# A change to a kernel

A Trainium2 kernel in Tile for eight cores. Each change is traced through the code before it is run; then its result is given, and at the end why.

## The inputs

From the reference program:

~~~python
kernel_name = 'mk_seq_postln_d1_jaxref_r8_49c361'
_drawn_inputs = setup_float32
def setup_float32(seed: int=0):
    np.random.seed(seed)
    _w = jnp.asarray
    def _L0_attn_setup():
        import jax, jax.numpy as jnp
        import numpy as np
        N_HEAD = 16
        N_EMBED = 256
        N_BLOCK = 256
        THETA = 10000.0
        def _rope_cos_sin(n_head, head_dim):
            freqs = THETA ** (-(jnp.arange(0, head_dim, 2, dtype=jnp.float32) / head_dim))
            t = jnp.arange(n_head, dtype=jnp.float32)
            ang = jnp.outer(t, freqs)
            return (jnp.cos(ang)[None, :, None, :], jnp.sin(ang)[None, :, None, :])
        def _apply_rope(x, cos, sin):
            B, H, T, hd = x.shape
            xp = x.reshape(B, H, T, hd // 2, 2)
            a, b = (xp[..., 0], xp[..., 1])
            out = jnp.stack([a * cos - b * sin, a * sin + b * cos], axis=-1)
            return out.reshape(B, H, T, hd)
        key = jax.random.key(0)
        ks = jax.random.split(key, 5)
        E = N_EMBED
        x = jax.random.normal(ks[0], (2, 256, E), dtype=jnp.float32)
        s = 1.0 / np.sqrt(E)
        w_attn = jax.random.normal(ks[1], (E, 3 * E), dtype=jnp.float32) * s
        b_attn = jnp.zeros((3 * E,), dtype=jnp.float32)
        w_proj = jax.random.normal(ks[2], (E, E), dtype=jnp.float32) * s
        b_proj = jnp.zeros((E,), dtype=jnp.float32)
        return {'x': x, 'w_attn': w_attn, 'b_attn': b_attn, 'w_proj': w_proj, 'b_proj': b_proj}
    _L0_attn_in = _L0_attn_setup()
    def _L0_ffn_setup():
        import jax, jax.numpy as jnp
        import numpy as np
        D_MODEL = 256
        FFN = 512
        N_EXPERTS = 8
        TOP_K = 2
        key = jax.random.key(0)
        k1, k2, k3, k4 = jax.random.split(key, 4)
        scale = 0.02
        hidden_states = jax.random.normal(k1, (4, 128, D_MODEL), dtype=jnp.float32)
        router_w = jax.random.normal(k2, (N_EXPERTS, D_MODEL), dtype=jnp.float32) * scale
        ws = jax.random.normal(k3, (N_EXPERTS, 2 * FFN, D_MODEL), dtype=jnp.float32) * scale
        w2s = jax.random.normal(k4, (N_EXPERTS, D_MODEL, FFN), dtype=jnp.float32) * scale
        return {'hidden_states': hidden_states, 'router_w': router_w, 'ws': ws, 'w2s': w2s}
    _L0_ffn_in = _L0_ffn_setup()
    _d = {'L0_attn_x': _L0_attn_in['x'], 'L0_attn_w_attn': _L0_attn_in['w_attn'], 'L0_attn_b_attn': _L0_attn_in['b_attn'], 'L0_attn_w_proj': _L0_attn_in['w_proj'], 'L0_attn_b_proj': _L0_attn_in['b_proj'], 'L0_ffn_router_w': _L0_ffn_in['router_w'], 'L0_ffn_ws': _L0_ffn_in['ws'], 'L0_ffn_w2s': _L0_ffn_in['w2s']}
    _x0 = _d['L0_attn_x']
    _d['L0_attn_x'] = jax.random.normal(jax.random.fold_in(jax.random.key(0), 1), (4, 512, 256), dtype=_x0.dtype)
    del _x0
    return _d
def setup_float32(seed=0):
    import zlib
    import numpy as np
    out = dict(_drawn_inputs(seed))
    spreads = {'L0_attn_b_attn': (0.0, 0.751), 'L0_attn_b_proj': (0.0, 0.1)}
    factors = {'L0_ffn_router_w': 3.812, 'L0_ffn_ws': 3.319, 'L0_ffn_w2s': 3.322}
    for name, (base, spread) in spreads.items():
        noise = np.random.default_rng([zlib.crc32(name.encode()), seed]).standard_normal(out[name].shape)
        drawn = base * np.exp(spread * noise) if base else spread * noise
        out[name] = jnp.asarray(drawn.astype(out[name].dtype))
    for name, factor in factors.items():
        out[name] = (out[name] * factor).astype(out[name].dtype)
    return out
def setup_inputs():
    return {k: jnp.asarray(v).astype(jnp.bfloat16) for k, v in setup_float32(0).items()}
~~~

## The kernel

This version passes the check below. Parts that the changes do not touch are left out, as marked.

~~~python
from contextlib import ExitStack
import concourse.bass as bass
from concourse import mybir
BF = mybir.dt.bfloat16
FH = mybir.dt.float16
F32 = mybir.dt.float32
U32 = mybir.dt.uint32
I32 = mybir.dt.int32
ALU = mybir.AluOpType
AX = mybir.AxisListType
ACTF = mybir.ActivationFunctionType
NEG = -1.0e30
EPS = 1e-5
LIM2 = 75.0 * 75.0
H, HD, E, D, T, CAP = 16, 16, 8, 256, 512, 64
# ... lines 16 to 27 left out
class Banks:
    def __init__(self, pool, banks):
        self.pool, self.banks, self.n = pool, banks, 0
    def tile(self, shape, dtype, name, tag=None):
        bank = self.banks[self.n % len(self.banks)]
        self.n += 1
        return self.pool.tile(shape, dtype, name=f"{name}_b{bank}_{self.n}", offset=2048 * bank)
def safe_path(nc, ins, pools, g, res):
    const, work, psS, psM, psO = pools
    x, w_attn, b_attn = ins["L0_attn_x"], ins["L0_attn_w_attn"], ins["L0_attn_b_attn"]
    id_b, ones, brow, wp, rw_sb = g["id_b"], g["ones"], g["brow"], g["wp"], g["rw_sb"]
    wsT, w2T, mhalf, wa = g["wsT"], g["w2T"], g["mhalf"], g["wa"]
    x_sb = const.tile([128, 4, D], BF, name="x_sb")
    h_sp = g["h_sp"]
    for pos, blk in enumerate((h_sp, 1 - h_sp, 3 - h_sp, 2 + h_sp)):
# ... lines 43 to 81 left out
    h_v = g["h_v"]
# ... lines 83 to 92 left out
    xT = const.tile([128, 2, T], BF, name="xT_s")
    for pos in range(4):
        p = psM.tile([128, 2, 128], BF, name="pm", tag="pm")
        for k in range(2):
            nc.tensor.transpose(p[:, k, :], x_sb[:, pos, k * 128:(k + 1) * 128], id_b[:])
        nc.vector.tensor_copy(xT[:, :, pos * 128:(pos + 1) * 128], p[:])
    kT = const.tile([128, 4, T], BF, name="kT_s")
    qT = const.tile([128, 4, 2, 128], BF, name="qT_s")
    xq = xT[:].rearrange("p k (s two t) -> p k s two t", s=2, two=2)
    for c in range(4):
        p = psM.tile([128, T], F32, name="pm", tag="pm")
# ... lines 104 to 106 left out
        nc.vector.tensor_copy(kT[:, c, :], p[:])
# ... lines 108 to 112 left out
    v = const.tile([128, 4, H, 17], BF, name="v_s")
    nc.vector.memset(v[:], 16.0)
    for pos in range(4):
        p = psM.tile([128, H, HD], F32, name="pm", tag="pm")
        for k in range(2):
            nc.tensor.matmul(p[:], xT[:, k, pos * 128:(pos + 1) * 128], wa[:, k, 2 * D:3 * D],
                             start=k == 0, stop=False)
        nc.tensor.matmul(p[:], ones[:], brow[:, 2 * D:3 * D], start=False, stop=True)
        nc.vector.tensor_copy(v[:, pos, :, 0:HD], p[:])
    def attention(s):
        n = 2 * (s + 1)
        diag = 2 * s
        negm = work.tile([128, H, 32], BF, name="negm", tag="negm")
        nc.vector.memset(negm[:], 0.0)
        qa = work.tile([128, 4, 128], BF, name="qa", tag="qa")
        o = psO.tile([128, H, 17], F32, name="po", tag="po")
        for c in range(4):
            for half in range(2):
                p = psS.tile([128, 2, 512], F32, name="ps", tag="ps")
                for jj in range(2):
                    r = slice(32 * (2 * half + jj), 32 * (2 * half + jj) + 32)
                    nc.tensor.matmul(p[:, jj, 0:n * 128], qT[r, c, s, :], kT[r, c, 0:n * 128],
# ... lines 135 to 139 left out
                nc.vector.tensor_reduce(negm[:, hh:hh + 2, 16:17], p[:, :, 0:n * 128], axis=AX.X,
# ... lines 141 to 143 left out
            nc.vector.tensor_tensor(qa[:, c, :], p[:], qT[:, c, s, :], op=ALU.add)
        for c in range(4):
            for half in range(2):
                p = psS.tile([128, 2, 512], F32, name="ps", tag="ps")
                for b in range(n):
                    for jj in range(2):
                        r = slice(32 * (2 * half + jj), 32 * (2 * half + jj) + 32)
                        nc.tensor.matmul(p[:, jj, b * 128:(b + 1) * 128], kT[r, c, b * 128:(b + 1) * 128],
                                         qa[r, c, :], start=True, stop=True)
                hh = 4 * c + 2 * half
                pT = work.tile([128, 2, 4, 128], BF, name="pT_s", tag="pT_s")
                nc.scalar.activation(pT[:, :, 0:n, :].rearrange("p h b q -> p h (b q)"), p[:, :, 0:n * 128], ACTF.Exp)
                nc.gpsimd.affine_select(out=pT[:, :, diag, :], in_=pT[:, :, diag, :],
                                        pattern=[[0, 2], [1, 128]], base=0, channel_multiplier=-1,
                                        compare_op=ALU.is_ge, fill=0.0)
                for jj in range(2):
                    for b in range(n):
                        nc.tensor.matmul(o[:, hh + jj, :], pT[:, jj, b, :], v[:, b, hh + jj, :],
                                         start=b == 0, stop=b == n - 1)
        rec = work.tile([128, H, 1], F32, name="rec_s", tag="rec_s")
        nc.vector.reciprocal(rec[:], o[:, :, 16:17])
        on = work.tile([128, H, HD], BF, name="on_s", tag="on_s")
        nc.vector.tensor_tensor(on[:], o[:, :, 0:HD], rec[:].to_broadcast([128, H, HD]), op=ALU.mult)
        oT = work.tile([128, 2, 128], BF, name="oT_s", tag="oT_s")
# ... lines 168 to 173 left out
        nc.tensor.matmul(y[:], ones[:], brow[:, 3 * D:4 * D], start=False, stop=False)
# ... lines 175 to 179 left out
    comb = const.tile([128, 2, E], F32, name="comb_s")
    acc = const.tile([128, 2, D], F32, name="acc_s")
    def post(s, y):
        layernorm(nc, work, x2[:, s, :], y[:], mhalf)
# ... lines 184 to 186 left out
        x2f = work.tile([128, 2, 128], F32, name="x2f_s", tag="x2f_s")
        nc.vector.tensor_copy(x2T[:, :, s, :], p[:])
        nc.vector.tensor_copy(x2f[:], p[:])
        lg = psM.tile([128, E], F32, name="pm", tag="pm")
        for k in range(2):
            nc.tensor.matmul(lg[:], x2f[:, k, :], rwT[:, k, :], start=k == 0, stop=k == 1)
        ls = work.tile([128, E], F32, name="ls_s", tag="ls_s")
        nc.vector.tensor_copy(ls[:], lg[:])
        top = work.tile([128, 8], F32, name="top_s", tag="top_s")
        idx = work.tile([128, 8], U32, name="idx_s", tag="idx_s")
        idf = work.tile([128, 2], F32, name="idf_s", tag="idf_s")
        nc.vector.max_with_indices(top[:], idx[:], ls[:])
        nc.vector.tensor_copy(idf[:], idx[:, 0:2])
        dl = work.tile([128, 1], F32, name="dl_s", tag="dl_s")
        w = work.tile([128, 2], F32, name="w_s", tag="w_s")
        nc.vector.tensor_tensor(dl[:], top[:, 0:1], top[:, 1:2], op=ALU.subtract)
        nc.scalar.activation(dl[:], dl[:], ACTF.Tanh, scale=0.5)
        nc.vector.tensor_scalar(w[:, 0:1], dl[:], 0.5, 0.5, op0=ALU.mult, op1=ALU.add)
        nc.vector.tensor_scalar(w[:, 1:2], dl[:], -0.5, 0.5, op0=ALU.mult, op1=ALU.add)
        c2 = work.tile([128, E], F32, name="c2_s", tag="c2_s")
        nc.vector.tensor_scalar(comb[:, s, :], iota8[:], idf[:, 0:1], w[:, 0:1], op0=ALU.is_equal, op1=ALU.mult)
        nc.vector.tensor_scalar(c2[:], iota8[:], idf[:, 1:2], w[:, 1:2], op0=ALU.is_equal, op1=ALU.mult)
        nc.vector.tensor_tensor(comb[:, s, :], comb[:, s, :], c2[:], op=ALU.add)
    def moe(e, s):
        p = psS.tile([128, 2, 4, 128], F32, name="ps", tag="ps")
        for gu in range(2):
            for i in range(4):
                for k in range(2):
                    nc.tensor.matmul(p[:, gu, i, :], wsT(e, k, 4 * gu + i),
                                     x2T[:, k, s, :], start=k == 0, stop=k == 1)
        sg = work.tile([128, 4, 128], BF, name="sg_s", tag="sg_s")
        nc.scalar.activation(sg[:], p[:, 0], ACTF.Silu)
        hT = work.tile([128, 4, 128], BF, name="hT_s", tag="hT_s")
        nc.vector.tensor_tensor(hT[:], p[:, 1], sg[:], op=ALU.mult)
        y = psO.tile([128, D], F32, name="po", tag="po")
        for i in range(4):
            nc.tensor.matmul(y[:], hT[:, i, :], w2T(e, i), start=i == 0, stop=i == 3)
        prev = x2[:, s, :] if e == 0 else acc[:, s, :]
        nc.vector.scalar_tensor_tensor(acc[:, s, :], y[:], comb[:, s, e:e + 1], prev, op0=ALU.mult, op1=ALU.add)
    for s in range(2):
        post(s, attention(s))
    for s in range(2):
        for e in range(E):
            moe(e, s)
    for s in range(2):
        layernorm(nc, work, res[:, s, :], acc[:, s, :], mhalf)
def kernel(tc, ins, outs):
# ... lines 234 to 239 left out
    with ExitStack() as st:
        const = st.enter_context(tc.sbuf_pool(name="const", bufs=1))
        work = st.enter_context(tc.sbuf_pool(name="work", bufs=2))
        big = st.enter_context(tc.sbuf_pool(name="big", bufs=4))
        psum = st.enter_context(tc.psum_pool(name="psum", bufs=1))
        st.enter_context(tc.manual_schedule())
        def bank(b, shape, dtype, name):
            return psum.tile(shape, dtype, name=name, offset=2048 * b)
        x_nat = const.tile([128, 4, D], BF, name="x_nat")
        nc.sync.dma_start(out=x_nat[:], in_=x[0].rearrange("(n p) d -> p n d", p=128))
# ... lines 250 to 253 left out
        rw_sb = const.tile([E, D], BF, name="rw_sb")
        nc.sync.dma_start(out=rw_sb[:], in_=rw[:, :])
# ... lines 256 to 262 left out
        bp = const.tile([128, 1, D], BF, name="bp")
        nc.scalar.dma_start(out=bv[:, 0], in_=b_attn[2 * D:3 * D].partition_broadcast(128))
        nc.scalar.dma_start(out=bp[:, 0], in_=b_proj[:].partition_broadcast(128))
# ... lines 266 to 274 left out
        warm = const.tile([128, 512], BF, name="warm")
        nc.vector.memset(warm[:], 0.0)
# ... lines 277 to 280 left out
        ind2 = ind[:].rearrange("p a b -> p (a b)")
        mhalf = const.tile([128, 1], F32, name="mhalf")
        nc.vector.memset(mhalf[:], -0.5)
        h_v = nc.vector.snap(nc.vector.partition_id() % 2)
        ones = const.tile([128, 128], BF, name="ones")
        nc.vector.memset(ones[:], 1.0)
        tri = const.tile([128, 128], BF, name="tri")
        nc.vector.memset(tri[:], 1.0)
        v = const.tile([128, 5, H, 17], FH, name="v")
# ... lines 290 to 292 left out
        nc.vector.memset(lim[:, 0:8], float(CAP) + 0.5)
        nc.vector.memset(lim[:, 8:10], -127.5)
        nc.vector.memset(lim[:, 10:11], 256.5)
        tiny = const.tile([128, 1], F32, name="tiny")
        nc.scalar.activation(tiny[:], mhalf[:], ACTF.Exp)
        nc.gpsimd.affine_select(out=id_b[:], in_=id_b[:], pattern=[[-1, 128]], base=0,
                                channel_multiplier=1, compare_op=ALU.is_equal, fill=0.0)
        par_i = const.tile([128, 1], I32, name="par_i")
        nc.gpsimd.iota(par_i[:], pattern=[[0, 1]], base=0, channel_multiplier=1)
        nc.gpsimd.affine_select(out=ind[:], in_=ind[:], pattern=[[-16, 8], [0, 16]], base=0,
                                channel_multiplier=1, compare_op=ALU.is_ge, fill=0.0)
        nc.gpsimd.affine_select(out=ind[:], in_=ind[:], pattern=[[16, 8], [0, 16]], base=15,
                                channel_multiplier=-1, compare_op=ALU.is_ge, fill=0.0)
        id_h = const.tile([128, 128], FH, name="id_h")
        nc.gpsimd.tensor_copy(id_h[:], id_b[:])
        nc.gpsimd.affine_select(out=tri[:], in_=tri[:], pattern=[[1, 128]], base=-1,
                                channel_multiplier=-1, compare_op=ALU.is_ge, fill=0.0)
        iom = const.tile([128, CAP], BF, name="iom")
        nc.gpsimd.iota(iom[:], pattern=[[1, CAP]], base=-128, channel_multiplier=0,
                       allow_small_or_imprecise_dtypes=True)
        brx = const.tile([128, 2, E], FH, name="brx")
        nc.gpsimd.memset(brx[:], 0.0)
        wpx = const.tile([128, 2, D + E], FH, name="wpx")
        nc.gpsimd.tensor_copy(wpx[:, :, 0:D], wp[:])
        d0 = bank(0, [128, 512], F32, "d0")
        for i in range(7):
            nc.tensor.matmul(d0[:], warm[:, 0:128], warm[:], start=True, stop=True)
        meo = const.tile([128, 2], F32, name="meo")
        nc.vector.tensor_scalar(par_i[:], par_i[:], 16, None, op0=ALU.bitwise_and)
        nc.vector.tensor_scalar(meo[:, 0:1], par_i[:], 8, None, op0=ALU.is_lt)
        nc.vector.tensor_scalar(meo[:, 1:2], par_i[:], 8, None, op0=ALU.is_gt)
        xT = const.tile([128, 2, T], BF, name="xT")
        px = [bank(6 + i, [128, 2, 2, 128], BF, f"px{i}") for i in range(2)]
        for n in range(4):
            for k in range(2):
                nc.tensor.transpose(px[n // 2][:, n % 2, k, :], x_nat[:, n, k * 128:(k + 1) * 128], id_b[:])
        for pos, blk in enumerate((h_v, 1 - h_v, 1 - h_v, h_v)):
            src = px[pos // 2][:, bass.ds(blk, 1)].rearrange("p o k t -> p (o k) t")
# ... lines 331 to 355 stand in the diff
                    nc.tensor.matmul(pq[s][:, c, :], wa[:, k, 128 * c:128 * (c + 1)],
                                     xT[:, k, 256 * s:256 * s + 128], start=k == 0, stop=False)
                nc.tensor.matmul(pq[s][:, c, :], brow[:, 128 * c:128 * (c + 1)], ones[:], start=False, stop=True)
        def k_proj(c):
            for k in range(2):
                nc.tensor.matmul(pk[c][:], wa[:, k, D + 128 * c:D + 128 * (c + 1)], xT[:, k, :],
                                 start=k == 0, stop=k == 1)
        def v_proj(pv, half):
            for i in range(2):
                pos = 2 * half + i
                for k in range(2):
                    nc.tensor.matmul(pv[:, i], xT[:, k, pos * 128:(pos + 1) * 128], wa[:, k, 2 * D:3 * D],
                                     start=k == 0, stop=k == 1)
        def v_out(pv, half):
            nc.vector.tensor_tensor(v[:, 2 * half:2 * half + 2, :, 0:HD], pv[:],
                                    bv[:].rearrange("p o (h d) -> p o h d", h=H).to_broadcast([128, 2, H, HD]),
                                    op=ALU.add)
        def bound(s):
# ... lines 374 to 385 stand in the diff
            t, kap, qap, dests, diag, s = rounds[r_no]
            p = bank(2 * (r_no % 2), [128, 2, 2, 2, 128], F32, f"ps{r_no}")
            for c in range(2):
                for jj in range(2):
                    r = slice(32 * (2 * t + jj), 32 * (2 * t + jj) + 32)
# ... lines 391 to 399 stand in the diff
                                        channel_multiplier=-1, compare_op=ALU.is_ge, fill=0.0)
            return pT
        def pv_acc(r_no, pT):
            t, kap, qap, dests, diag, _ = rounds[r_no]
            for c in range(2):
                for jj in range(2):
                    for e in range(2):
                        hh = 8 * c + 4 * t + 2 * jj + e
                        for s, vap in dests:
                            nc.tensor.matmul(o[s][:, hh, :], pT[:, jj, c, e, :], vap[:, hh, :],
                                             start=not begun[s], stop=True, skip_group_check=True)
                            begun[s] = True
        def q_of(s):
            return lambda r, c: qz[r, s, c]
        def k_of(pos):
            return lambda r, c: kT[r, c, pos * 128:(pos + 1) * 128]
        kvar = const.tile([128, 2, 128], FH, name="kvar")
        qvar = const.tile([128, 1, 512], FH, name="qvar")
        qvar4 = qvar[:].rearrange("p o (c e t) -> p (o c) e t", c=2, e=2)
# ... lines 419 to 475 stand in the diff
        x2h = [const.tile([128, D], FH, name=f"x2h{s}") for s in range(2)]
        frow = const.tile([1, 2, 11], F32, name="frow")
        xg = [const.tile([128, 2, E, CAP], FH, name=f"xg{s}") for s in range(2)]
        wT = [const.tile([128, 4, 128], FH, name=f"wT{s}") for s in range(2)]
        sel = [const.tile([128, E, CAP], BF, name=f"sel{s}") for s in range(2)]
        sw = [const.tile([128, E, CAP], FH, name=f"sw{s}") for s in range(2)]
        on = [const.tile([128, H, HD], FH, name=f"on{s}") for s in range(2)]
        top = [const.tile([128, 8], F32, name=f"top{s}") for s in range(2)]
        rs = [const.tile([128, 1], F32, name=f"rs{s}") for s in range(2)]
        dl = [const.tile([128, 1], F32, name=f"dl{s}") for s in range(2)]
        m1 = [const.tile([128, E], F32, name=f"m1{s}") for s in range(2)]
# ... lines 487 to 499 stand in the diff
            nc.vector.tensor_copy(rwcT[:], p[:])
        def r3():
            p = bank(4, [128, 2], F32, "pbp")
            for j in range(2):
                nc.tensor.matmul(p[:, j:j + 1], brow[:, 3 * D + 128 * j:3 * D + 128 * (j + 1)], ones[:, 0:1],
                                 start=True, stop=True)
            nc.vector.tensor_copy(bpT[:], p[:])
            p = bank(5, [128, 2, E], F32, "pwx")
            for k in range(2):
                for g in range(2):
                    for j in range(2):
                        nc.tensor.matmul(p[:, k, :], wpT[:, j, k * 128:(k + 1) * 128], rwcT[:, g, j, :],
                                         start=g + j == 0, stop=g + j == 2)
            nc.vector.tensor_copy(wpx[:, :, D:D + E], p[:])
        def r4():
            p = bank(4, [1, E], F32, "pbx")
# ... lines 516 to 519 left out
            nc.vector.tensor_tensor(brx[0:1, 1, :], p[:], brx[0:1, 0, :], op=ALU.subtract)
        def y_pre(s, b):
            y[s] = bank(b, [128, D + E], F32, f"y{s}")
            nc.tensor.matmul(y[s][:, 0:D], id_h[:], xb[:, s, :], start=True, stop=True)
            for g in range(2):
                for k in range(2):
                    nc.tensor.matmul(y[s][:, D:D + E], xT[:, k, 256 * s:256 * s + 128], rwcT[:, g, k, :],
                                     start=False, stop=True, skip_group_check=True)
                nc.tensor.matmul(y[s][:, D:D + E], ones[:], brx[:, g, :], start=False, stop=True,
                                 skip_group_check=True)
        def c1_norm(s):
            rec = work.tile([128, H, 1], F32, name="rec", tag="rec")
            nc.vector.reciprocal(rec[:], o[s][:, :, 16:17])
            nc.vector.tensor_tensor(on[s][:], o[s][:, :, 0:HD], rec[:].to_broadcast([128, H, HD]), op=ALU.mult)
        def c2_transpose(s, b):
            p = bank(b, [128, 2, 128], FH, f"po{s}")
            for k in range(2):
                nc.tensor.transpose(p[:, k, :], on[s][:, 8 * k:8 * k + 8, :], id_h[:])
            oT[s] = work.tile([128, 2, 128], FH, name="oT", tag="oT")
            nc.vector.tensor_copy(oT[s][:], p[:])
        def c3_proj(s):
# ... lines 541 to 551 stand in the diff
            rk = bank(b, [128, E], F32, f"rk{s}")
            nc.tensor.matmul(rk[:], tri[:], mx[s][:, 0:8], start=True, stop=True)
            pos = work.tile([128, E], BF, name="pos", tag="pos")
            nc.vector.scalar_tensor_tensor(pos[:], mx[s][:, 0:8], -128.0, rk[:], op0=ALU.mult, op1=ALU.add)
            for hf in range(2):
                es = slice(4 * hf, 4 * hf + 4)
                nc.vector.tensor_tensor(sel[s][:, es], pos[:, es].unsqueeze(2).to_broadcast([128, 4, CAP]),
                                        iom[:].unsqueeze(1).to_broadcast([128, 4, CAP]), op=ALU.is_equal)
            nc.vector.tensor_scalar(x2h[s][:], y[s][:, 0:D], mv[s][:, 0:1], rs[s][:], op0=ALU.subtract, op1=ALU.mult)
# ... lines 561 to 578 stand in the diff
            nc.vector.tensor_scalar(cw1[:], m1[s][:], th[:], None, op0=ALU.mult)
            cw = work.tile([128, E], FH, name="cw", tag="cw")
            nc.vector.scalar_tensor_tensor(cw[:], mx[s][:, 0:8], wl[:], cw1[:], op0=ALU.mult, op1=ALU.add)
            nc.gpsimd.tensor_tensor(sw[s][:], sel[s][:], cw[:].unsqueeze(2).to_broadcast([128, E, CAP]), op=ALU.mult)
        def c7_flag(s, b):
            cn = bank(b, [1, 10], F32, f"cn{s}")
            nc.tensor.matmul(cn[:], ones[:, 0:1], mx[s][:], start=True, stop=True)
            nc.vector.tensor_copy(frow[:, s, 0:8], cn[:, 0:8])
            nc.vector.tensor_scalar(frow[:, s, 8:10], cn[:, 8:10], -1.0, None, op0=ALU.mult)
            nc.vector.tensor_reduce(frow[:, s, 10:11], cn[:, 0:8], axis=AX.X, op=ALU.add)
        def c8_weights(s, b):
            p = bank(b, [128, 4, 128], FH, f"pw{s}")
            for q in range(4):
                nc.tensor.transpose(p[:, q, :], sw[s][:, 2 * q:2 * q + 2, :], id_h[:])
            nc.scalar.copy(wT[s][:], p[:])
        hTs, pes = {}, {}
        def gu(s, e, b):
            p = bank(b, [128, 2, 4, CAP], F32, f"pe{s}{e}")
            for g in range(2):
                for i in range(4):
                    for k in range(2):
# ... lines 600 to 632 stand in the diff
                ps[r + 2] = qk(r + 2)
            if mid:
                mid()
            if r and rounds[r - 1][4]:
                pv_acc(r - 1, pTs[r - 1])
# ... lines 638 to 715 stand in the diff
        combine(1, 3, accB)
        flag = nc.values_load(bad[0:1, 0:1], min_val=0, max_val=1)
        h_sp = nc.sync.snap(nc.sync.partition_id() % 2)
        with tc.If(flag > 0, preferred_fallthrough_block=False):
# ... lines 720 to 726 stand in the diff
        ov = out[:, :, :].rearrange("b (k p) f -> k p b f", p=128)
        with tc.collective(replica_groups=[list(range(8))], shared_outs=[a[:] for a in allo], sems=2) as cc:
            for s in range(2):
                if s == 1:
                    layernorm(nc, work, fin[1][:], accB[:], mhalf)
                cc.remote_dma_broadcast_einops(allo[s][:], fin[s][:], remote_sem=cc.sems[s], repeat="R p f -> S p R f")
            for s in range(2):
                cc.wait_inc(cc.sems[s], 16, acquire=[allo[s][:]])
        for s in range(2):
            av = allo[s][:].rearrange("p (b h) f -> h p b f", h=2)
            for hh in range(2):
                blk = hh if s == 0 else 3 - hh
                (nc.sync if s == 0 or hh == 0 else nc.scalar).dma_start(out=ov[blk], in_=av[hh])
~~~

## The check

Each version is built for the chip and then run in the instruction-level simulator with its race detector on. The run must end, and the outputs must be finite and agree with the reference within bounds. A version can fail by a data race, a semaphore race, a deadlock, NaN or inf, wrong values, a read of memory that it has not written, or a refusal by the build. The simulator fills memory that was never written with NaN and refuses most reads of bytes that still belong to an earlier tile. Tile gives a tile its slot at its first write; tiles of one tag take their slots in the order in which the code first writes them, while other ready work may be reordered; a deadlock over slots is found when the kernel is built. The race detector takes semaphore waits and drains, with what follows from them, as order. Queue order serves between TensorE's matmuls and transposes, except in the row-tile case below; on another engine it does not order a compute instruction's write after an earlier compute instruction's read, whatever the distance. It also counts as data races, when nothing orders them, two engines on one PSUM bank and 32-partition quadrant, reads included; two matmuls from different row tiles of one tiling mode into one bank and quadrant; and two Pool instructions in which different Q7 cores both read or both write the same 16 partitions, the cores being counted from each operand's start partition. A wait on an engine's compute instruction covers its earlier compute instructions. Most reads of SBUF or PSUM bytes last written under another tensor's name are refused, padding included.

## Change 1, to the kernel above

~~~diff
--- before.py
+++ after.py
@@ -331,25 +331,27 @@
             nc.vector.tensor_copy(xT[:, :, pos * 128:(pos + 1) * 128], src)
         rst = const.tile([E, 6], F32, name="rst")
         rmv = const.tile([E, 2], F32, name="rmv")
-        nc.vector.bn_stats(rst[:], rw_sb[:])
-        nc.vector.bn_aggr(rmv[:], rst[:])
         rwc = const.tile([E, 2, D], FH, name="rwc")
         rwf = const.tile([E, D], F32, name="rwf")
-        nc.gpsimd.tensor_scalar(rwf[:], rw_sb[:], rmv[:, 0:1], None, op0=ALU.subtract)
-        nc.gpsimd.tensor_copy(rwc[:, 0, :], rwf[:])
-        nc.gpsimd.tensor_tensor(rwc[:, 1, :], rwf[:], rwc[:, 0, :], op=ALU.subtract)
+        def r0():
+            nc.vector.bn_stats(rst[:], rw_sb[:])
+            nc.vector.bn_aggr(rmv[:], rst[:])
+            nc.gpsimd.tensor_scalar(rwf[:], rw_sb[:], rmv[:, 0:1], None, op0=ALU.subtract)
+            nc.gpsimd.tensor_copy(rwc[:, 0, :], rwf[:])
+            nc.gpsimd.tensor_tensor(rwc[:, 1, :], rwf[:], rwc[:, 0, :], op=ALU.subtract)
         mx = [const.tile([128, 10], BF, name=f"mx{s}") for s in range(2)]
         qz = const.tile([128, 2, 2, 2, 128], FH, name="qz")
         kT = const.tile([128, 2, T], FH, name="kT")
         sqk = const.tile([128, 2, T], BF, name="sqk")
         km2 = const.tile([128, 2], F32, name="km2")
         qm2 = const.tile([128, 2, 2], F32, name="qm2")
-        pq = [bank(4, [128, 2, 128], F32, "pq0"), bank(7, [128, 2, 128], F32, "pq1")]
-        pqn = [bank(5, [128, 2, 128], F32, "pqn0"), bank(6, [128, 2, 128], F32, "pqn1")]
-        pk = [bank(0, [128, T], F32, "pk0"), bank(2, [128, T], F32, "pk1")]
-        pkn = [bank(1, [128, T], F32, "pkn0"), bank(3, [128, T], F32, "pkn1")]
+        pq = [bank(0, [128, 2, 128], F32, "pq0"), bank(4, [128, 2, 128], F32, "pq1")]
+        pqn = [bank(1, [128, 2, 128], F32, "pqn0"), bank(5, [128, 2, 128], F32, "pqn1")]
+        pk = [bank(6, [128, T], F32, "pk0"), bank(7, [128, T], F32, "pk1")]
+        pkn = [bank(2, [128, T], F32, "pkn0"), bank(3, [128, T], F32, "pkn1")]
         sqq = [const.tile([128, 2, 128], BF, name=f"sqq{s}") for s in range(2)]
-        sc = const.tile([128, 2], F32, name="sc")
+        sc = const.tile([128, 1], F32, name="sc")
+        ok = const.tile([128, 2], F32, name="ok")
         def q_proj(s):
             for c in range(2):
                 for k in range(2):
@@ -374,12 +376,6 @@
             for c in range(2):
                 nc.vector.tensor_scalar(mx[s][:, 8 + c:9 + c], km2[:, c:c + 1], qm2[:, s, c:c + 1], LIM2,
                                         op0=ALU.mult, op1=ALU.is_le)
-        def scale(s, b):
-            cnt = bank(b, [128, 1], F32, f"cnt{s}")
-            terms = [(i, c) for i in range(s + 1) for c in range(2)]
-            for n, (i, c) in enumerate(terms):
-                nc.tensor.matmul(cnt[:], ones[:], mx[i][:, 8 + c:9 + c], start=n == 0, stop=n == len(terms) - 1)
-            nc.vector.tensor_scalar(sc[:, s:s + 1], cnt[:], 256.0 * (s + 1) - 0.5, None, op0=ALU.is_gt)
         rounds = []
         begun = [False, False]
         def qk(r_no):
@@ -391,9 +387,8 @@
                     nc.tensor.matmul(p[:, jj, c], kap(r, c), qap(r, c), start=True, stop=True)
             return p
         def ex(r_no, p):
-            s = rounds[r_no][5]
             pT = big.tile([128, 2, 2, 2, 128], BF, name="pT", tag="pT")
-            nc.scalar.activation(pT[:], p[:], ACTF.Exp, scale=sc[:, s:s + 1])
+            nc.scalar.activation(pT[:], p[:], ACTF.Exp, scale=sc[:] if rounds[r_no][5] else 1.0)
             if rounds[r_no][4]:
                 pf = pT[:].rearrange("p a b e q -> p (a b e) q")
                 nc.gpsimd.affine_select(out=pf, in_=pf, pattern=[[0, 8], [1, 128]], base=0,
@@ -419,57 +414,65 @@
         vvar = const.tile([128, 2, H * 17], FH, name="vvar")
         vvar4 = vvar[:].rearrange("p s (h d) -> p s h d", h=H)
         var = [(t, lambda r, c: kvar[r, c], lambda r, c: qvar4[r, c],
-                [(0, vvar4[:, 0]), (1, vvar4[:, 1])], False, 1) for t in range(2)]
-        dgB = [(t, k_of(2), q_of(1), [(1, v[:, 2])], True, 1) for t in range(2)]
+                [(0, vvar4[:, 0]), (1, vvar4[:, 1])], False, False) for t in range(2)]
+        dgB = [(t, k_of(2), q_of(1), [(1, v[:, 2])], True, False) for t in range(2)]
         for t in range(2):
-            rounds.append((t, k_of(0), q_of(0), [(0, v[:, 0])], True, 0))
-        rounds += [dgB[0], var[0], var[1], dgB[1]]
+            rounds.append((t, k_of(0), q_of(0), [(0, v[:, 0])], True, True))
+        rounds += var + dgB
         for t in range(2):
             for pos in (0, 1):
-                rounds.append((t, k_of(pos), q_of(1), [(1, v[:, pos])], False, 1))
+                rounds.append((t, k_of(pos), q_of(1), [(1, v[:, pos])], False, False))
+        def q_sq(s):
+            nc.scalar.activation(sqq[s][:], pq[s][:], ACTF.Square)
+        q_proj(0)
+        q_sq(0)
+        q_proj(1)
+        q_sq(1)
         k_proj(0)
         nc.scalar.activation(sqk[:, 0, :], pk[0][:], ACTF.Square)
         k_proj(1)
         nc.scalar.activation(sqk[:, 1, :], pk[1][:], ACTF.Square)
-        q_proj(0)
-        nc.scalar.activation(sqq[0][:], pq[0][:], ACTF.Square)
-        nc.tensor.matmul(pkn[0][:], ind2, sqk[:, 0, :], start=True, stop=True)
-        nc.vector.tensor_reduce(km2[:, 0:1], pkn[0][:], axis=AX.X, op=ALU.max)
-        q_proj(1)
-        nc.tensor.matmul(pkn[1][:], ind2, sqk[:, 1, :], start=True, stop=True)
-        nc.vector.tensor_reduce(km2[:, 1:2], pkn[1][:], axis=AX.X, op=ALU.max)
-        nc.tensor.matmul(pqn[0][:], ind2, sqq[0][:], start=True, stop=True)
-        nc.vector.tensor_reduce(qm2[:, 0], pqn[0][:], axis=AX.X, op=ALU.max)
+        r0()
+        for s in range(2):
+            nc.tensor.matmul(pqn[s][:], ind2, sqq[s][:], start=True, stop=True)
+            nc.vector.tensor_reduce(qm2[:, s], pqn[s][:], axis=AX.X, op=ALU.max)
+        for c in range(2):
+            nc.tensor.matmul(pkn[c][:], ind2, sqk[:, c, :], start=True, stop=True)
+            nc.vector.tensor_reduce(km2[:, c:c + 1], pkn[c][:], axis=AX.X, op=ALU.max)
         for e in range(2):
             nc.scalar.activation(qz[:, 0, :, e, :], pq[0][:], ACTF.Copy, scale=meo[:, e:e + 1])
+        for ts in (slice(0, 128), slice(128, T)):
+            for c in range(2):
+                nc.scalar.copy(kT[:, c, ts], pk[c][:, ts])
+        pv0 = bank(5, [128, 2, H, HD], F32, "pv0")
+        v_proj(pv0, 0)
+        ps = {0: qk(0)}
+        bound(0)
+        cnt = bank(2, [128, 1], F32, "cnt")
         for c in range(2):
-            nc.scalar.copy(kT[:, c, :], pk[c][:])
-        nc.scalar.activation(sqq[1][:], pq[1][:], ACTF.Square)
-        pv0 = bank(4, [128, 2, H, HD], F32, "pv0")
-        v_proj(pv0, 0)
-        bound(0)
-        scale(0, 5)
-        ps = {0: qk(0)}
+            nc.tensor.matmul(cnt[:], ones[:], mx[0][:, 8 + c:9 + c], start=c == 0, stop=c == 1)
+        bound(1)
+        nc.vector.tensor_scalar(sc[:], cnt[:], 255.5, None, op0=ALU.is_gt)
+        nc.vector.tensor_copy(ok[:], mx[1][:, 8:10])
+        for c in range(2):
+            nc.vector.scalar_tensor_tensor(qz[:, 1, c], pq[1][:, c, :].unsqueeze(1).to_broadcast([128, 2, 128]),
+                                           ok[:, c:c + 1], meo[:].unsqueeze(2).to_broadcast([128, 2, 128]),
+                                           op0=ALU.mult, op1=ALU.mult)
         ps[1] = qk(1)
-        nc.vector.tensor_tensor(qz[:, 1], pq[1][:].unsqueeze(2).to_broadcast([128, 2, 2, 128]),
-                                meo[:].unsqueeze(1).unsqueeze(3).to_broadcast([128, 2, 2, 128]), op=ALU.mult)
-        nc.tensor.matmul(pqn[1][:], ind2, sqq[1][:], start=True, stop=True)
-        nc.vector.tensor_reduce(qm2[:, 1], pqn[1][:], axis=AX.X, op=ALU.max)
-        bound(1)
-        pv1 = bank(5, [128, 2, H, HD], F32, "pv1")
+        nc.vector.tensor_copy(qvar[:], qz[:].rearrange("p s c e t -> p s (c e t)")[:, bass.ds(1 - h_v, 1), :])
+        nc.vector.tensor_copy(kvar[:], kT[:, :, bass.ds((3 - 2 * h_v) * 128, 128)])
+        pv1 = bank(4, [128, 2, H, HD], F32, "pv1")
         v_proj(pv1, 1)
-        scale(1, 6)
         o = [bank(6 + s, [128, H, 17], F32, f"o{s}") for s in range(2)]
         v_out(pv0, 0)
-        nc.vector.tensor_copy(qvar[:], qz[:].rearrange("p s c e t -> p s (c e t)")[:, bass.ds(1 - h_v, 1), :])
-        nc.vector.tensor_copy(kvar[:], kT[:, :, bass.ds((3 - 2 * h_v) * 128, 128)])
         v_out(pv1, 1)
         vf = v[:].rearrange("p n h d -> p n (h d)")
         nc.vector.tensor_copy(vvar[:, 0:1, :], vf[:, bass.ds(4 - 3 * h_v, 1), :])
         nc.vector.tensor_copy(vvar[:, 1:2, :], vf[:, bass.ds(3 + h_v, 1), :])
         xb = const.tile([128, 2, D], FH, name="xb")
-        for s, blk in enumerate((h_v, 3 - h_v)):
-            nc.vector.tensor_tensor(xb[:, s:s + 1, :], x_nat[:, bass.ds(blk, 1), :], bp[:], op=ALU.add)
+        def x_own():
+            for s, blk in enumerate((h_v, 3 - h_v)):
+                nc.vector.tensor_tensor(xb[:, s:s + 1, :], x_nat[:, bass.ds(blk, 1), :], bp[:], op=ALU.add)
         rwcT = const.tile([128, 2, 2, E], FH, name="rwcT")
         wpT = const.tile([128, 2, D], BF, name="wpT")
         bpT = const.tile([128, 2], BF, name="bpT")
@@ -487,13 +490,13 @@
         mv = [const.tile([128, 2], F32, name=f"mv{s}") for s in range(2)]
         y, oT = [None, None], [None, None]
         def r1():
-            p = bank(4, [128, 2, D], BF, "pwp")
+            p = bank(5, [128, 2, D], BF, "pwp")
             for k in range(2):
                 for j in range(2):
                     nc.tensor.transpose(p[:, j, k * 128:(k + 1) * 128], wp[:, k, j * 128:(j + 1) * 128], id_b[:])
             nc.vector.tensor_copy(wpT[:], p[:])
         def r2():
-            p = bank(5, [128, 2, 2, E], FH, "prw")
+            p = bank(4, [128, 2, 2, E], FH, "prw")
             for g in range(2):
                 for k in range(2):
                     nc.tensor.transpose(p[:, g, k, :], rwc[:, g, k * 128:(k + 1) * 128], id_h[0:E, 0:E])
@@ -541,11 +544,11 @@
             for k in range(2):
                 nc.tensor.matmul(y[s][:], oT[s][:, k, :], wpx[:, k, :], start=False, stop=True, skip_group_check=True)
             lg = y[s][:, D:D + E]
-            nc.vector.max(top[s][:], lg)
-            nc.vector.tensor_scalar(mx[s][:, 0:8], lg, top[s][:, 1:2], None, op0=ALU.is_ge)
             stats = work.tile([128, 6], F32, name="stats", tag="stats")
             nc.vector.bn_stats(stats[:], y[s][:, 0:D])
+            nc.vector.max(top[s][:], lg)
             nc.vector.bn_aggr(mv[s][:], stats[:])
+            nc.vector.tensor_scalar(mx[s][:, 0:8], lg, top[s][:, 1:2], None, op0=ALU.is_ge)
             nc.vector.tensor_scalar(rs[s][:], mv[s][:, 1:2], EPS, None, op0=ALU.add)
             nc.gpsimd.tensor_tensor(rs[s][:], rs[s][:], mhalf[:], op=ALU.pow)
         def c4_select(s, b):
@@ -561,18 +564,24 @@
             nc.vector.tensor_scalar(m1[s][:], y[s][:, D:D + E], top[s][:, 0:1], None, op0=ALU.is_ge)
             nc.vector.scalar_tensor_tensor(dl[s][:], top[s][:, 0:1], top[s][:, 1:2], rs[s][:],
                                            op0=ALU.subtract, op1=ALU.mult)
+        pgs = {}
         def c5_gather(s, hf, b):
             es = slice(4 * hf, 4 * hf + 4)
             pg = bank(b, [128, 2, 4, CAP], F32, f"pg{s}{hf}")
             for k in range(2):
                 nc.tensor.matmul(pg[:, k], x2h[s][:, k * 128:(k + 1) * 128], sel[s][:, es], start=True, stop=True)
+            pgs[s, hf] = pg
+        def c5_copy(s, hf):
+            es = slice(4 * hf, 4 * hf + 4)
             if hf == 0:
-                nc.vector.tensor_copy(xg[s][:, :, es], pg[:])
+                nc.vector.tensor_copy(xg[s][:, :, es], pgs[s, hf][:])
             else:
-                nc.scalar.copy(xg[s][:, :, es], pg[:])
+                nc.scalar.copy(xg[s][:, :, es], pgs[s, hf][:])
+        ths = [const.tile([128, 1], F32, name=f"th{s}") for s in range(2)]
+        def c6_tanh(s):
+            nc.scalar.activation(ths[s][:], dl[s][:], ACTF.Tanh, scale=0.5)
         def c6_weights(s):
-            th = work.tile([128, 1], F32, name="th", tag="th")
-            nc.scalar.activation(th[:], dl[s][:], ACTF.Tanh, scale=0.5)
+            th = ths[s]
             wl = work.tile([128, 1], F32, name="wl", tag="wl")
             nc.vector.tensor_scalar(wl[:], th[:], -0.5, 0.5, op0=ALU.mult, op1=ALU.add)
             cw1 = work.tile([128, E], F32, name="cw1", tag="cw1")
@@ -600,33 +609,39 @@
                         nc.tensor.matmul(p[:, g, i, :], wsT(e, k, 4 * g + i), xg[s][:, k, e, :],
                                          start=k == 0, stop=k == 1)
             pes[s, e] = p
-        def act(s, e):
-            p = pes[s, e]
-            sg = work.tile([128, 4, CAP], BF, name="sg", tag="sg", bufs=4)
-            nc.scalar.activation(sg[:], p[:, 0], ACTF.Silu)
-            hT = work.tile([128, 4, CAP], BF, name="hT", tag="hT", bufs=6)
-            nc.vector.tensor_tensor(hT[:], p[:, 1], sg[:], op=ALU.mult)
+        sgs = {}
+        def si(s, e):
+            sg = work.tile([128, 4, CAP], BF, name="sg", tag="sg", bufs=6)
+            nc.scalar.activation(sg[:], pes[s, e][:, 0], ACTF.Silu)
+            sgs[s, e] = sg
+        def hm(s, e):
+            hT = work.tile([128, 4, CAP], BF, name="hT", tag="hT", bufs=8)
+            nc.vector.tensor_tensor(hT[:], pes[s, e][:, 1], sgs[s, e][:], op=ALU.mult)
             hTs[s, e] = hT
         def expert(s, e, b):
             gu(s, e, b)
-            act(s, e)
-        yss = {}
+            si(s, e)
+            hm(s, e)
+        yss, yes = {}, {}
         def w2(s, q, b):
             ye = bank(b, [128, D], F32, f"ye{s}{q}")
             for i in range(4):
                 for e in range(2):
                     nc.tensor.matmul(ye[64 * e:64 * e + 64, :], hTs[s, 2 * q + e][:, i, :], w2T(2 * q + e, i),
                                      start=i == 0, stop=i == 3)
+            yes[s, q] = ye
+        def ysc(s, q):
             ys = work.tile([128, D], BF, name="ys", tag="ys", bufs=3)
-            nc.scalar.copy(ys[:], ye[:])
+            nc.scalar.copy(ys[:], yes[s, q][:])
             yss[s, q] = ys
         def combine(s, q, acc):
             nc.tensor.matmul(acc[:], wT[s][:, q, :], yss[s, q][:], start=False, stop=True, skip_group_check=True)
         pTs = {}
         def fill(n):
             for _ in range(n):
-                nc.tensor.matmul(o[1][:], warm[:, 0:128], warm[:, 0:H * 17], start=False, stop=True,
+                nc.tensor.matmul(o[1][:], warm[:, 0:128], warm[:, 0:H * 17], start=not begun[1], stop=True,
                                  skip_group_check=True)
+                begun[1] = True
         def step(r, mid=None):
             pTs[r] = ex(r, ps[r])
             if r + 2 < len(rounds):
@@ -638,78 +653,130 @@
             if not rounds[r][4]:
                 pv_acc(r, pTs[r])
         step(0)
+        fill(1)
+        step(1)
         r1()
-        step(1)
         r2()
+        fill(1)
         step(2)
         r3()
         step(3)
         r4()
+        x_own()
         step(4)
-        y_pre(0, 4)
-        step(5)
+        y_pre(0, 5)
         c1_norm(0)
-        c2_transpose(0, 5)
+        c2_transpose(0, 4)
+        step(5, lambda: c3_proj(0))
         step(6)
-        c3_proj(0)
-        step(7, lambda: c4_select(0, 5))
+        c4_select(0, 4)
+        fill(1)
+        step(7)
+        fill(1)
         step(8)
+        fill(1)
         c5_gather(0, 0, 6)
-        c5_gather(0, 1, 5)
+        c5_copy(0, 0)
+        c5_gather(0, 1, 4)
         step(9)
-        y_pre(1, 4)
+        c6_tanh(0)
+        nc.scalar.activation(tiny[:], mhalf[:], ACTF.Silu)
+        c5_copy(0, 1)
+        y_pre(1, 5)
+        c1_norm(1)
+        gu(0, 0, 0)
+        c2_transpose(1, 7)
+        gu(0, 1, 1)
+        si(0, 0)
+        si(0, 1)
         c6_weights(0)
-        accA = bank(5, [128, D], F32, "accA")
+        c3_proj(1)
+        hm(0, 0)
+        gu(0, 2, 2)
+        si(0, 2)
+        c4_select(1, 7)
+        hm(0, 1)
+        gu(0, 3, 0)
+        si(0, 3)
+        w2(0, 0, 3)
+        ysc(0, 0)
+        c8_weights(0, 6)
+        hm(0, 2)
+        gu(0, 4, 1)
+        c5_gather(1, 0, 7)
+        c5_copy(1, 0)
+        c5_gather(1, 1, 5)
+        c5_copy(1, 1)
+        si(0, 4)
+        c6_tanh(1)
+        hm(0, 3)
+        gu(0, 5, 2)
+        si(0, 5)
+        accA = bank(4, [128, D], F32, "accA")
         nc.tensor.matmul(accA[:], id_h[:], x2h[0][:], start=True, stop=True)
-        expert(0, 0, 0)
-        c1_norm(1)
-        expert(0, 1, 1)
-        c2_transpose(1, 7)
-        expert(0, 2, 2)
-        c3_proj(1)
-        expert(0, 3, 0)
-        c4_select(1, 7)
-        w2(0, 0, 3)
-        c8_weights(0, 6)
-        gu(0, 4, 1)
         w2(0, 1, 3)
-        c5_gather(1, 0, 7)
-        c5_gather(1, 1, 4)
-        act(0, 4)
-        expert(0, 5, 2)
+        ysc(0, 1)
+        hm(0, 4)
         combine(0, 0, accA)
+        gu(1, 0, 0)
+        si(1, 0)
+        c6_weights(1)
+        hm(0, 5)
         combine(0, 1, accA)
-        c6_weights(1)
-        accB = bank(4, [128, D], F32, "accB")
+        gu(1, 1, 1)
+        si(1, 1)
+        hm(1, 0)
+        w2(0, 2, 6)
+        ysc(0, 2)
+        gu(1, 2, 2)
+        si(1, 2)
+        hm(1, 1)
+        c8_weights(1, 3)
+        accB = bank(5, [128, D], F32, "accB")
         nc.tensor.matmul(accB[:], id_h[:], x2h[1][:], start=True, stop=True)
-        expert(1, 0, 0)
-        w2(0, 2, 3)
-        expert(1, 1, 1)
+        gu(1, 3, 0)
+        si(1, 3)
+        hm(1, 2)
+        combine(0, 2, accA)
+        w2(1, 0, 6)
+        ysc(1, 0)
         c7_flag(0, 7)
         c7_flag(1, 7)
         over = const.tile([1, 2, 11], F32, name="over")
         nc.vector.tensor_tensor(over[:], frow[:], lim[:].unsqueeze(1).to_broadcast([1, 2, 11]), op=ALU.is_gt)
         bad = const.tile([1, 1], I32, name="bad")
         nc.vector.tensor_reduce(bad[:], over[:], axis=AX.XY, op=ALU.max)
-        expert(1, 2, 2)
-        combine(0, 2, accA)
-        c8_weights(1, 6)
-        w2(1, 0, 3)
-        expert(1, 3, 0)
-        expert(1, 4, 1)
+        gu(0, 6, 1)
+        si(0, 6)
+        hm(1, 3)
         combine(1, 0, accB)
+        gu(0, 7, 2)
+        si(0, 7)
+        hm(0, 6)
         w2(1, 1, 3)
-        expert(1, 5, 2)
-        expert(0, 6, 0)
+        ysc(1, 1)
+        gu(1, 4, 0)
+        si(1, 4)
+        hm(0, 7)
         combine(1, 1, accB)
+        gu(1, 5, 1)
+        si(1, 5)
+        hm(1, 4)
+        w2(0, 3, 6)
+        ysc(0, 3)
+        hm(1, 5)
+        gu(1, 6, 2)
+        si(1, 6)
+        combine(0, 3, accA)
+        hm(1, 6)
+        gu(1, 7, 0)
+        si(1, 7)
         w2(1, 2, 3)
-        expert(0, 7, 1)
-        expert(1, 6, 2)
+        ysc(1, 2)
+        hm(1, 7)
         combine(1, 2, accB)
-        w2(0, 3, 3)
-        expert(1, 7, 0)
-        combine(0, 3, accA)
         w2(1, 3, 7)
+        ysc(1, 3)
         fin = [const.tile([128, D], BF, name=f"fin{s}") for s in range(2)]
         allo = [const.tile([128, 8, D], BF, name=f"allo{s}") for s in range(2)]
         layernorm(nc, work, fin[0][:], accA[:], mhalf)
@@ -720,7 +787,7 @@
             res = const.tile([128, 2, D], FH, name="res")
             g = dict(id_b=id_b, ones=ones, brow=brow, wp=wp, rw_sb=rw_sb, wsT=wsT, w2T=w2T, mhalf=mhalf, wa=wa,
                      h_sp=h_sp, h_v=h_v)
-            pools = (const, work, Banks(psum, (0, 2)), Banks(psum, (6, 7)), Banks(psum, (5,)))
+            pools = (const, work, Banks(psum, (0, 2)), Banks(psum, (6, 7)), Banks(psum, (4,)))
             safe_path(nc, ins, pools, g, res)
             nc.vector.tensor_copy(fin[0][:], res[:, 0, :])
             nc.vector.tensor_copy(accB[:], res[:, 1, :])
~~~

### Trace

1. Hunks in order.
- `r0()` wraps the router-centring ops (`rst`, `rmv`, `rwf`, `rwc`).
- `pq`, `pqn`, `pk`, `pkn` move to banks 0/4, 1/5, 6/7, 2/3. `sc` shrinks to `[128, 1]`, `ok` is new, and `scale()` goes.
- `ex` takes `sc[:]` or `1.0`.
- Rounds become dg, dg, var, var, dgB, dgB, then four more. The projection block is reordered, with `cnt` in bank 2, `pv0` in 5 and `pv1` in 4; `x_own` is deferred.
- `r1` and `r2` swap banks 5 and 4. `c3_proj` is reordered.
- Gather and copy are split, as are tanh and weights (`ths`).
- `act` becomes `si`/`hm` (`sg` 6 slots, `hT` 8), and `w2` becomes `w2`/`ysc`. `fill` may start the group.
- The whole tail order changes; `accA` is in bank 4 and `accB` in bank 5. The safe path's last pool uses bank 4.

2. Is anything read before `r0` or `x_own` writes it? Outside `r0` itself, `rwc` is first read in the printed code by `r2`'s transposes, after `step(1)`; `r0()` is called before the norm matmuls. `xb` is read by `y_pre(0, 5)`, and `x_own()` stands after `r4()` and before `step(4)`. Both writers precede. The Pool ops in `r0` all start at partition 0 with 8 partitions, so one Q7 core serves them.

3. Projection banks, one at a time.
- Bank 0: `d0` (never read), `pq0` (Square, then the `qz[:, 0]` copies), then `qk(0)`, which takes 4 KiB, banks 0 and 1. `pqn0` in bank 1 is reduced into `qm2[:, 0]` earlier.
- Banks 6 and 7: `px0`/`px1` are drained by the `xT` copies before `k_proj`; `pk0`/`pk1` are last read by the split `kT` copies; then `o`.
- Bank 5: `pqn1` is reduced, then `pv0`.
- Bank 2: `pkn0` is reduced, `cnt` is written and read by `sc`, then `qk(1)` over banks 2 and 3.
- Bank 4: `pq1` is last read by the `qz[:, 1, c]` writes, then `pv1`.

Each last access of the old tile stands before the first write of the new one, so the order that Tile makes has no backward edge here.

4. Do two engines meet on `pq1`'s bank? ACT reads it for `sqq[1]`, DVE later for `qz[:, 1, c]`. DVE's operand `ok` comes from `mx[1][:, 8:10]`, from `qm2[:, 1]`, from `pqn1`, whose matmul reads `sqq[1]`. The data chain orders the two reads.

5. Is the new `scalar_tensor_tensor` legal? in0 is `[128, 2, 128]` from PSUM; the scalar is the F32 column `ok[:, c:c + 1]`; in1 is `meo` broadcast to `[128, 2, 128]` in SBUF; the output `qz[:, 1, c]` is `[e, t]`, FH, in SBUF. Only one tensor input is in PSUM, which meets the Trainium skill's PSUM page. The value is q·ok·meo, so with ok = 1 it equals the old product.

6. Is the overflow guard still equivalent? Round tuples give `True` only to rounds 0 and 1, whose scale `sc` is 1 when `cnt` > 255.5; 128 partitions times two columns give 256. Other rounds use 1.0 with masked `qz[:, 1]`. A gap: for `h_v` = 1, `qvar` takes `qz` block 0, which is not masked. That matters only where a bound fails, and then `frow[:, s, 8:10]` against -127.5 still raises `bad`, so the fast result is replaced. Whether these inputs break the bound cannot be computed here. Query and key entries have variance near 1.56, so norms near 5 are usual and a product of 75 is far off.

7. Accumulation of `o`. Step 0 calls no `pv_acc`. `fill(1)` then runs with `start=not begun[1]` = True over all 272 columns of `o[1]` with zeros: bits cleared, zeros written, bits set, `begun[1]` True. Later writes add onto zero. `o[0]` starts at step 1 with hh = 0, and its other heads find clear bits and overwrite. Step 2 adds rounds 1 and 2; step 3 adds round 3; from there `o[0]` is complete, since `dests` with 0 occur only in rounds 0 to 3. `c1_norm(0)` follows step 4. `o[1]` gets rounds 2 to 9, and `c1_norm(1)` follows step 9; the last `fill` is before that.

8. Score banks and row tiles. Even rounds use banks 0 and 1, odd ones 2 and 3, and `jj` selects the bank, so two row tiles of one round do not share one. Round 8 (t = 1) follows round 6 (t = 0) in the same banks; `ex(6)` is traced before `qk(8)`, so ACT's read stands between. Round 2 reads `qvar` and `kvar`, written before `step(0)`.

9. Banks 4 to 7 in the middle.
- Bank 5: `pv0`, `pwp`, `pwx`, `y0`, `y1`. `y0`'s last printed reads are in `c4_select(0, 4)` (`x2h`, `m1`), before `y_pre(1, 5)`. Then `pg11`, after `c4_select(1, 7)`, then `accB`.
- Bank 4: `pv1`, `prw`, `pbp`, `pbx`, `po0`, `rk0`, `pg01` (copied by `c5_copy(0, 1)`), `accA`.
- Bank 6: `o0`, `pg00`, `pw0`, `ye02`, `ye10`, `ye03`, each evacuated before the next.
- Bank 7: `o1`, `po1`, `rk1`, `pg10`, `cn0`, `cn1`, `ye13`.

None overlaps.

10. Expert banks 0 to 2: does any `gu` overwrite a tile whose `hm` comes later?
- First: `gu(0, 3, 0)` follows `hm(0, 0)`; `gu(0, 4, 1)` follows `hm(0, 1)`.
- Middle: `gu(1, 1, 1)` follows `hm(0, 4)`; `gu(0, 6, 1)` follows `hm(1, 1)`; `gu(0, 7, 2)` follows `hm(1, 2)`.
- Last: `gu(1, 5, 1)` follows `hm(0, 6)`; `gu(1, 6, 2)` follows `hm(0, 7)`; `gu(1, 7, 0)` follows `hm(1, 4)`.

`hm` needs `sg` from `si`, so ACT's and DVE's reads of one bank are ordered by data. Bank 3: `ye00`, `ye01`, `pw1`, `ye11`, `ye12`, each copied out first.

11. Slot deadlock?
- `hT`, 8 slots, order 00..05, 10..13, 06, 07, 14..17. The ninth (`hm(1, 2)`) needs `w2(0, 0)`; the eleventh `w2(0, 1)`; the thirteenth `w2(0, 2, 6)`; the fifteenth `w2(1, 0, 6)`. All are earlier in the code.
- `ys`, 3 slots, order 00, 01, 02, 10, 11, 03, 12, 13. The fourth needs `combine(0, 0)`, the sixth `combine(0, 2)`, the eighth `combine(1, 1)`; all earlier.
- `sg`, 6 slots: `si(1, 0)` needs `hm(0, 0)`, far back.

No cycle forms.

12. Completeness and producers. `gu` covers e = 0..7 for both s, each with `si` and `hm`; `w2` and `ysc` cover q = 0..3 twice. `combine(1, 3, accB)` stays at the end. `wT[1]` comes from `c8_weights(1, 3)` before `combine(1, 0)`. `c6_tanh(s)` precedes `c6_weights(s)` and follows `c4_select(s)`. The extra Silu on `tiny` reads the initialised `mhalf`.

13. Safe path. `accB` (bank 5) is written there and read by the second layernorm. The pools use 0–3, 6–7 and 4; bank 4's `accA` was last read by `layernorm` into `fin[0]`. The bank swap is consistent. SBUF growth is about 2 KiB (four 512-byte slots).

14. Weighing. No step ended in a fault. The riskiest new access is `fill` starting `o[1]`; `begun[1] = True` beside `start=not begun[1]` keeps later partial sums from being cleared. Residual doubt lies in the unmasked `qvar` for odd cores and the unprinted lines. The forecast is a pass.

Verdict before the run: it passes the check (chance of passing: 88 in 100).

### Result

The version passed the check.

## Why change 1 passed

A near version read memory that it had not written, or went out of bounds:

~~~text
concourse.bass_interp.WorkerFailure: Worker process crashed during simulation: 1 (exit code 1), 2 (exit code 1), 3 (exit code 1), 4 (exit code 1), 5 (exit code 1), 6 (exit code 1), 7 (exit code 1), 8 (exit code 1)
Worker 1 raised RuntimeError: Attempt to read data for psum tensor o1_304 (id: 18) accessed memory that's potentially conflicting with
- pk1_221 (line 247, id: 9)
(The other workers' errors are in this exception's `raised`, and on stderr.)
~~~

From that version to this one:

~~~diff
--- before.py
+++ after.py
@@ -640,6 +640,7 @@
         def fill(n):
             for _ in range(n):
-                nc.tensor.matmul(o[1][:], warm[:, 0:128], warm[:, 0:H * 17], start=False, stop=True,
+                nc.tensor.matmul(o[1][:], warm[:, 0:128], warm[:, 0:H * 17], start=not begun[1], stop=True,
                                  skip_group_check=True)
+                begun[1] = True
         def step(r, mid=None):
             pTs[r] = ex(r, ps[r])
~~~

The place most likely to break is the first write to `o[1]`. It sits in bank 7 (`bank(6 + s, ...)`), which the change also gives to `pk1`. The `k_proj(1)` matmuls filled all 512 columns there, so by the PSUM page their `has_written` bits are set.

`step(0)` calls no `pv_acc`, so the new `fill(1)` after it is the first write to `o[1]`. With `start=False`, a matmul adds where the bit is set, so it reads what `pk1` left. The near version's message says this: a read for `o1_304` met bytes of `pk1_221`. The rule comes from the check (most reads of another tensor's bytes are refused) and from the PSUM page (add where the bit is set).

With `start=not begun[1]` the first fill clears the bank's bits and writes its 272 columns of zeros; `begun[1] = True` makes later fills and `pv_acc` add onto that.

Not run: in the near version `begun[1]` stays False until `pv_acc(2)` in step 2, whose first matmul into `o[1]` would clear the bits and let every head overwrite. The stale sums would then likely be discarded, so the message alone shows no wrong output.

On a chip. No chip run of this version is shown, and a pass in the simulator leaves that open.

The trace in hindsight. One step is partly false, without bearing on the result: step 6 gives key entries a variance near 1.56, but `k_proj` adds no bias row, so the keys that the bound sees have a variance near 1; 1.56 holds for the queries. Step 7 decided it: it took `fill(1)` as the first write to `o[1]` and closed it with `start=not begun[1]` = True, bits cleared and zeros written. With step 3, which put `pk1` in bank 7 before `o`, that is the place where the near version stopped. Step 14 gave a different reason for the pair of lines, sums kept from being cleared; the near run shows the danger was stale `pk1` data being added. Step 6's distance from the bound of 75 was a guess about the drawn inputs; the pass shows that the outputs agreed, but not whether `bad` was raised. Step 9 spoke of printed reads only. The slot counts of step 11 recount correctly, and the pass bears them out.

To carry over. When a change adds filler matmuls that can run before the real accumulation group, check that the first write to that PSUM tile has `start=True`, since the bank's previous tile may have left its bits set.
